# A change to a kernel

A Trainium2 kernel in raw Bass for eight cores. Each change is traced through the code before it is run; then its result is given, and at the end why.

## The inputs

From the reference program:

~~~python
kernel_name = 'mk_cond_seq_d2_seqx_r2_253ef5'
~~~

The reference program's inputs, by name, type and shape, before any split over the cores:

~~~text
x: float32 [4, 1024, 512]
itok_B_34_63: int32 [4]
fside_Bx16xSxS_0: float32 [4, 16, 1024, 1024]
condB_theta: float32 [4]
condB_phi: float32 [4]
mask_Bx1xSxS_bk0: bool [4, 1, 1024, 1024]
L0_cond_W_ada: float32 [512, 1024]
L0_cond_b_ada: float32 [1024]
L0_cond_Wq: float32 [512, 512]
L0_cond_bq: float32 [512]
L0_cond_Wk: float32 [512, 512]
L0_cond_bk: float32 [512]
L0_cond_Wv: float32 [512, 512]
L0_cond_bv: float32 [512]
L0_cond_Wo: float32 [512, 512]
L0_cond_bo: float32 [512]
L0_cond_W1: float32 [512, 2048]
L0_cond_b1: float32 [2048]
L0_cond_W2: float32 [2048, 512]
L0_cond_b2: float32 [512]
L0_cond_g2: float32 [512]
L0_cond_beta2: float32 [512]
~~~

## The kernel

This version passes the check below. Parts that the changes do not touch are left out, as marked.

~~~python
import math
import numpy as np
import concourse.bass as bass
from concourse import mybir
from concourse.alu_op_type import AluOpType as ALU
ACT = mybir.ActivationFunctionType
F32 = mybir.dt.float32
F32R = mybir.dt.float32r
BF16 = mybir.dt.bfloat16
U8 = mybir.dt.uint8
I32 = mybir.dt.int32
CORES = 8
P = 128
B, S, D, H, F = 4, 1024, 512, 16, 2048
SHARE = CORES // B
OWN = S // SHARE
CH = 512
NC = S // CH
DH = D // H
KT = D // P
FT = F // P
GH = P // DH
NG = H // GH
NT = OWN // P
NK = S // P
UNITS = NG * NT
STEPS = UNITS * GH
HALVES = 2 * UNITS
HALF = D // 2
TERMS = 3
RING = 13
PROJ = 1 + NC
PROJ_MM = TERMS * KT
EPS = 1e-5
MASKED = -1e30
RESCALE = 4000.0
TWO_PI = 2.0 * math.pi
SIN_MAX = 3.1415925
ROUND = 1.5 * 2.0 ** 23
GELU = 1.702
LAG = 2
NU = 4
WRING = 4
NCN = 4
ADA_W = DH
WARM_X, WARM_ADA, WARM_PROJ = 58, 6, 14
KB = 1024
PARAMS = (("freq", HALF // P), ("turns", 2), ("b_ada", 2 * KT), ("bq", NG), ("bk", NG), ("b1", FT), ("g2", KT), ("beta2", KT))
SPLIT = ((0, 0), (0, 1), (1, 0))
def wait_if(eng, sem, value):
    if value > 0:
        eng.wait_ge(sem, value)
class Memory:
    def __init__(self, nc):
        self.nc, self.at = nc, 0
        self.base = -(-nc.sbuf_base // 64) * 64
    def room(self, nbytes):
        start, self.at = self.at, self.at + -(-nbytes // 32) * 32
        return start
    def put(self, place, name, shape, dt=F32):
        return self.nc.alloc_sbuf_tensor_at(name, shape, dt, offset=self.base + place)
    def new(self, name, shape, dt=F32):
        size = int(np.prod(shape[1:])) * mybir.dt.size(dt)
        return self.put(self.room(size), name, shape, dt)
def build_program(nc, io):
    mem = Memory(nc)
    new, put = mem.new, mem.put
    ident = new("ident", [P, P])
    identr = new("identr", [P, P], F32R)
    small = {n: new(n, s, d) for n, s, d in (
        ("tok_i", [P, 1], I32), ("tim", [P, 1], F32), ("quo", [P, 1], F32), ("rem", [P, 1], F32),
        ("quo_hi", [P, 1], F32R), ("ang", [P, 2, 4], F32), ("turn", [P, 2, 4], F32), ("trig", [P, 2, 4], F32),
        ("scale1", [P, KT], F32), ("shift", [P, KT], F32),
        ("params", [P, io["params"].shape[1]], F32), ("bqs", [P, NG], F32), ("b1s", [P, FT], F32), ("nsin", [P, 2], F32),
        ("stats", [P, NK, 6], F32), ("mom", [P, NK, 2], F32), ("rstd", [P, NK], F32), ("nmr", [P, NK], F32),
        ("stats2", [P, NT, 6], F32), ("mom2", [P, NT, 2], F32), ("rstd2", [P, NT], F32),
        ("negmax", [P, STEPS], F32), ("half_max", [P, GH], F32), ("rowsum", [P, 2, GH], F32), ("rinv", [P, 2, GH], F32),
        ("eps", [P, 1], F32), ("poison", [P, NT], F32), ("rbT", [P, P], F32), ("cn", [P, NCN, P], F32),
        ("silu", [P, KT, ADA_W], F32), ("ada_row", [P, 2 * P], F32))}
    tok_i, tim, quo, rem, quo_hi, ang, turn_, trig = (small[n] for n in (
        "tok_i", "tim", "quo", "rem", "quo_hi", "ang", "turn", "trig"))
    scale1, shift, bqs, b1s, nsin, stats, mom, rstd, nmr = (small[n] for n in (
        "scale1", "shift", "bqs", "b1s", "nsin", "stats", "mom", "rstd", "nmr"))
    stats2, mom2, rstd2, silu, ada_row = (small[n] for n in ("stats2", "mom2", "rstd2", "silu", "ada_row"))
    eps, negmax, half_max, rowsum, rinv, poison, rbT, cn = (small[n] for n in (
        "eps", "negmax", "half_max", "rowsum", "rinv", "poison", "rbT", "cn"))
    params, at = {}, 0
# ... lines 88 to 90 left out
    freq, turns, bada, bq, bk, b1, g2, beta2 = (params[n] for n, _ in PARAMS)
# ... lines 92 to 94 left out
    at_probT, at_mask, at_c = mem.room(32 * KB), mem.room(8 * KB), mem.room(16 * KB)
    at_wqk, at_wraw, at_stage, at_bv = mem.room(8 * KB), mem.room(4 * KB), mem.room(4 * KB), mem.room(2 * KB)
# ... lines 97 to 101 left out
    vst = put(at_v, "vst", [P, NK, D])
    row = [put(at_ring + r * 4 * KB, f"row{r}", [P, S]) for r in range(RING)]
    probT = [put(at_probT + r * 16 * KB, f"probT{r}", [P, GH, NK, P]) for r in range(2)]
# ... lines 105 to 109 left out
    wv_raw = put(at_k[1], "wv_raw", [P, KT, D])
    mask8 = put(at_q + 4 * KB, "mask8", [P, NT, S], U8)
    wv = [put(at_c + p * 8 * KB, f"wv{p}", [P, KT, D], F32R) for p in range(2)]
    bv = put(at_bv, "bv", [P, D])
    wo_raw = put(at_x[1] + 8 * KB, "wo_raw", [P, KT, D])
    wo = [put(a, f"wo{p}", [P, KT, D], F32R) for p, a in enumerate((at_k[0], at_wqk))]
    bo, b2 = (put(at_wraw + i * 2 * KB, n, [P, D]) for i, n in enumerate(("bo", "b2")))
    x2 = put(at_mask, "x2", [P, NT, D])
    hn = put(at_stage, "hn", [P, D])
    hfull = put(at_stage + 2 * KB, "hfull", [P, KT, P])
    hT = [put(at_probT + p * 8 * KB, f"hT{p}", [P, KT, OWN], F32R) for p in range(2)]
    w_raw = [put(at_x[1] + r * 4 * KB, f"w_raw{r}", [P, 2, D]) for r in range(WRING)]
    w_part = [[put(a + p * 4 * KB, f"w_part{r}_{p}", [P, 2, D], F32R) for p in range(2)]
              for r, a in enumerate((at_ring, at_ring + 8 * KB, at_k[1], at_q))]
    at_u = at_ring + 16 * KB
    u = [[put(at_u + (2 * r + p) * 2 * KB, f"u{r}_{p}", [P, OWN], F32R) for p in range(2)] for r in range(NU)]
    sig = [put(at_u + (2 * NU + r) * 2 * KB, f"sig{r}", [P, OWN]) for r in range(2)]
    uf = [put(at_u + (2 * NU + 2 + r) * 2 * KB, f"uf{r}", [P, OWN]) for r in range(2)]
    out_sb = put(at_v, "out_sb", [P, NT, D])
    ps_s = [nc.alloc_psum_tensor(f"ps_s{j}", [P, CH], F32) for j in range(GH)]
    ps_pT = [nc.alloc_psum_tensor(f"ps_pT{r}", [P, CH], F32) for r in range(2)]
    ps_x, ps_ctx = (nc.alloc_psum_tensor(n, [P, CH], F32) for n in ("ps_x", "ps_ctx"))
# ... lines 132 to 155 left out
    rinv_done, rb_turned, rbT_out, pv_done, cn_done, c_hi, c_lo, poison_done = (sem(n) for n in (
        "rinv_done", "rb_turned", "rbT_out", "pv_done", "cn_done", "c_hi", "c_lo", "poison_done"))
    wo_hi, wo_lo, o_mm, x2_done, ln2_step, mom2_done, std2_done, hn_done = (sem(n) for n in (
        "wo_hi", "wo_lo", "o_mm", "x2_done", "ln2_step", "mom2_done", "std2_done", "hn_done"))
    hT_ready, h_aff, h_late, h_hi, h_lo = (sem(n) for n in ("hT_ready", "h_aff", "h_late", "h_hi", "h_lo"))
# ... lines 161 to 163 left out
    SC = 1.0 / math.sqrt(DH)
    EARLY = [("proj", 0), ("proj", 1), ("v", 0), ("v", 1), ("v", 2), ("v", 3), ("proj", 2)]
    TURN_AT = 4
    V_AT = {0: (5,), 1: (6, 7)}
    early_bank = {("proj", 0): ps_x, ("proj", 1): ps_ctx, ("v", 0): ps_x, ("v", 1): ps_ctx, ("v", 2): ps_x,
                  ("v", 3): ps_ctx, ("proj", 2): ps_x, ("v", 4): ps_ctx, ("v", 5): ps_x, ("v", 6): ps_ctx, ("v", 7): ps_x}
    PROJ_AT = {2: (3, 0, 12), 3: (4, 0, 6), 4: (4, 6, 12), 5: (5, 0, 6), 6: (5, 6, 12)}
    for a, first in ((2, 7), (3, 15)):
        for i, (start, n) in enumerate(((first, 2), (first + 2, 3), (first + 5, 3))):
            for k in range(n):
                PROJ_AT[start + k] = (PROJ * a + i, k * PROJ_MM // n, (k + 1) * PROJ_MM // n)
    WQ_AT, WK_AT = {4: 2, 12: 3}, {7: 2, 15: 3}
    POOL_WQK_AT = {1: (12, 12), 2: (22, 26), 3: (38, 43)}
    WO_AT, WO_LOAD_AT = 26, 23
    FIRST_O = UNITS - NT
    OUTPUT_AT = {2 * FIRST_O + 6: 0, 2 * FIRST_O + 8: 1}
    def on_act(s, half):
        return half == 0 or s % GH == 1
    def part_of(n, p):
        a, i = divmod(n, PROJ)
        return qp[a % 2][p][:] if i == 0 else kp[a % 2][p][:, (i - 1) * CH:i * CH]
    def bias_of(n):
        a, i = divmod(n, PROJ)
        return bqs[:, a:a + 1] if i == 0 else bk[:, a:a + 1]
    def proj_bank(n):
        return early_bank[("proj", n)][:] if n < PROJ else ps_x[:]
    def turned_unit(g):
        w = g // 2 - 1
        return w if 0 <= w < UNITS else None
    def weighted_unit(g):
        w = g // 2 - 2
        return w if 0 <= w < UNITS else None
    def finished_unit(g):
        w = (g - 5) // 2
        return w if g % 2 == 1 and 0 <= w < UNITS else None
    C_LAG = 6
    AHEAD = WRING - LAG + 1
    ROTATE_AT = range(4, 4 + 2 * NT, 2)
    EARLY_T = 2
    block = nc.Block()
    with block:
        @block.sync
        def _(sp):
            def load_x(i):
                c, r = divmod(i, NK // 4)
                sp.dma_start(xin[c][:, 2 * r:2 * r + 2, :], io["x"][:, 2 * i:2 * i + 2, :]).then_inc(x_loaded[i], 16)
            def load_wqk(a):
                if a:
                    sp.wait_ge(wq_lo, a)
                    sp.wait_ge(wk_lo, a)
                sp.dma_start(wqk_raw[:], io["wqk"][a]).then_inc(wqk_loaded, 16)
            def load_bias(s):
                un, j = divmod(s, GH)
                a, t = divmod(un, NT)
                if s >= RING:
                    sp.wait_ge(pT_ready, 2 * (s - RING + 1))
                sp.dma_start(row[s % RING][:], io["bias"][a * GH + j, t * P:(t + 1) * P, :]).then_inc(bias_loaded[s % RING], 16)
            def load_w(f):
                r = f % WRING
                if f >= WRING:
                    sp.wait_ge(w_lo, f - WRING + 1)
                elif r < 2:
                    sp.wait_ge(proj_mm, NG * PROJ)
                else:
                    sp.wait_ge(wo_lo, KT)
                sp.dma_start(w_raw[r][:], io["W12"][f]).then_inc(w_loaded[r], 16)
# ... lines 230 to 243 left out
            load_wqk(1)
            for s in range(GH, RING):
                load_bias(s)
            for g in range(HALVES):
                w = turned_unit(g)
                if w is not None:
                    for s in range(GH * w + 2 * (g % 2), GH * w + 2 * (g % 2) + 2):
                        if s + RING < STEPS:
                            load_bias(s + RING)
                if g in (2, 8):
                    load_wqk(2 if g == 2 else 3)
                if WO_LOAD_AT <= g < WO_LOAD_AT + KT:
                    i = g - WO_LOAD_AT
                    if i == 0:
                        sp.wait_ge(proj_mm, NG * PROJ)
                    sp.dma_start(wo_raw[:, i], io["Wo"][:, i]).then_inc(wo_loaded[i], 16)
                if g == WO_LOAD_AT + KT:
                    sp.wait_ge(wk_lo, NG)
                    sp.wait_ge(wq_lo, NG)
# ... lines 263 to 274 left out
        def _(pool):
            pool.memset(ident[:], 0.0).then_inc(ident_step, 1)
            pool.wait_ge(ident_step, 1)
            pool.affine_select(out=ident[:], in_=ident[:], compare_op=ALU.not_equal, fill=1.0, base=0,
                               pattern=[[-1, P]], channel_multiplier=1).then_inc(ident_step, 1)
            pool.wait_ge(ident_step, 2)
            pool.tensor_copy(identr[:], ident[:]).then_inc(ident_step, 1)
            def low_wk(a):
                pool.wait_ge(wk_hi, a + 1)
                pool.tensor_tensor(wqk[1][:, 1], wqk_raw[:, 1], wqk[0][:, 1].bitcast(F32), ALU.subtract).then_inc(wk_lo, 1)
            def low_wq(a):
                pool.wait_ge(wq_hi, a + 1)
                pool.tensor_tensor(wqk[1][:, 0], wqk_raw[:, 0], wqk[0][:, 0].bitcast(F32), ALU.subtract).then_inc(wq_lo, 1)
            def low_wo(kt):
                pool.wait_ge(wo_hi, kt + 1)
                pool.tensor_tensor(wo[1][:, kt], wo_raw[:, kt], wo[0][:, kt].bitcast(F32), ALU.subtract).then_inc(wo_lo, 1)
            def low_context(w):
                pool.wait_ge(c_hi, w + 1)
                a, t = divmod(w, NT)
                cols = slice(t * P, (t + 1) * P)
                pool.tensor_tensor(ctx[1][:, a, cols], cn[:, w % NCN, :], ctx[0][:, a, cols].bitcast(F32), ALU.subtract).then_inc(c_lo, 1)
            def low_w(f):
                r = f % WRING
                pool.wait_ge(w_hi, f + 1)
                pool.tensor_tensor(w_part[r][1][:], w_raw[r][:], w_part[r][0][:].bitcast(F32), ALU.subtract).then_inc(w_lo, 1)
            for kt in range(KT):
                pool.wait_ge(wv_hi, kt + 1)
                pool.tensor_tensor(wv[1][:, kt], wv_raw[:, kt], wv[0][:, kt].bitcast(F32), ALU.subtract).then_inc(wv_lo, 1)
            for s in range(STEPS):
                un, j = divmod(s, GH)
                if j == 0 and un < NT:
                    pool.wait_ge(mask_done, un + 1)
                pool.wait_ge(bias_loaded[s % RING], 16 * (s // RING + 1))
                pool.tensor_tensor(row[s % RING][:], row[s % RING][:], maskneg[:, un % NT, :], ALU.add).then_inc(mask_added, 1)
                if s == GH - 1:
                    pool.tensor_scalar(b1s[:], b1, GELU, None, ALU.mult).then_inc(b1s_done, 1)
                    pool.tensor_scalar(nsin[:], trig[:, 0, 2:4], -1.0, None, ALU.mult).then_inc(nsin_done, 1)
                for a, (first, second) in POOL_WQK_AT.items():
                    if s == first:
# ... lines 314 to 317 left out
                    low_context(un - C_LAG)
            for w in range(UNITS - C_LAG, FIRST_O):
                low_context(w)
            for kt in range(KT):
                low_wo(kt)
            low_context(UNITS - 4)
            low_context(UNITS - 3)
            low_w(0)
            low_context(UNITS - 2)
            low_w(1)
            low_context(UNITS - 1)
            low_w(2)
            low_w(3)
            for t in range(NT):
                pool.wait_ge(hn_done, t + 1)
                pool.wait_ge(rows_loaded, 16 * 2)
                pool.tensor_tensor(x2[:, t, :], x2[:, t, :], b2[:], ALU.add).then_inc(x2b_done, 1)
        @block.tensor
        def _(pe):
            def project(n, lo, hi):
                a, i = divmod(n, PROJ)
                c = max(i - 1, 0)
                if lo == 0:
                    pe.wait_ge(wk_lo if i else wq_lo, a + 1)
                todo = [(kt, x, y) for kt in range(KT) for x, y in SPLIT]
                for m in range(lo, hi):
                    kt, x, y = todo[m]
                    if n < PROJ and m % TERMS == 0:
                        pe.wait_ge(x_lo, c * KT + kt + 1)
                    mm = pe.matmul(proj_bank(n), wqk[x][:, min(i, 1), kt, :], xT[c][y][:, kt, :], start=(m == 0), stop=(m == len(todo) - 1))
                if hi == len(todo):
                    mm.then_inc(proj_mm, 1)
            def values_of(i):
                c, r = divmod(i, NK // 2)
                for kt in range(KT):
                    if i == 0:
                        pe.wait_ge(wv_lo, kt + 1)
                    for x, y in SPLIT:
                        mm = pe.matmul(early_bank[("v", i)][:], xT[c][x][:, kt, r * P:(r + 1) * P], wv[y][:, kt, :],
                                       start=(kt == 0 and x + y == 0), stop=(kt == KT - 1 and x == 1))
                mm.then_inc(v_mm, 1)
            def turn_own(first):
                for r in range(first, first + 2):
                    pe.wait_ge(xn_own, r + 1)
                    for kt in range(KT):
                        tr = pe.transpose(ps_s[kt][:, r * P:(r + 1) * P], xin[0][:, r, kt * P:(kt + 1) * P], ident[:])
                        if r == NK // 2 - 1:
                            tr.then_inc(xT_ready, 1)
            def turn_other():
                for kt in range(KT):
                    pe.wait_ge(xfull_done, kt + 1)
                    for r in range(NK // 2):
                        if kt == 0:
                            pe.wait_ge(xn_other, r + 1)
                        tr = pe.transpose(ps_s[kt][:, r * P:(r + 1) * P], xin[1][:, r, kt * P:(kt + 1) * P], ident[:])
                    tr.then_inc(xT_ready, 1)
            def scores(g):
                un, half = divmod(g, 2)
# ... lines 376 to 380 left out
                else:
                    pe.wait_ge(max_done if half == 0 else half_done, GH * (un if half == 0 else un + 1))
                qcols, kcols = slice(t * P, (t + 1) * P), slice(half * CH, (half + 1) * CH)
                for n, (x, y) in enumerate(SPLIT):
                    for j in range(GH):
                        rows = slice(j * DH, (j + 1) * DH)
                        mm = pe.matmul(ps_s[j][:], qp[a % 2][x][rows, qcols], kp[a % 2][y][rows, kcols], start=(n == 0), stop=(n == TERMS - 1))
                mm.then_inc(qk_done, 1)
            def turn(s):
                pe.wait_ge(exp_done, s + 1)
                for half in range(2):
                    wait_if(pe, pT_out[half], s)
                    for m in range(NK // 2):
                        kt = half * (NK // 2) + m
                        tr = pe.transpose(ps_pT[half][:, m * P:(m + 1) * P], row[s % RING][:, kt * P:(kt + 1) * P], ident[:])
                    tr.then_inc(pT_ready, 1)
            def turn_rb(w):
                pe.wait_ge(rinv_done, w + 1)
                if w == 0:
                    pe.wait_ge(v_done, NK)
                wait_if(pe, cn_done, w)
                for j in range(GH):
                    tr = pe.matmul(ps_ctx[j * DH:(j + 1) * DH, P:2 * P], rinv[:, w % 2, j:j + 1].to_broadcast([P, DH]), ident[:], start=True, stop=True)
                    tr.then_inc(rb_turned, 1)
            def context(w, tiles):
                a = w // NT
                if 0 in tiles:
                    pe.wait_ge(pT_out[0], GH * (w + 1))
                    pe.wait_ge(v_done, NK)
                    pe.wait_ge(rbT_out, w + 1)
                if NK // 2 in tiles:
                    pe.wait_ge(pT_out[1], GH * (w + 1))
                for kt in tiles:
                    for j in range(GH):
                        cols = slice((a * GH + j) * DH, (a * GH + j + 1) * DH)
                        mm = pe.matmul(ps_ctx[j * DH:(j + 1) * DH, 0:P], vst[:, kt, cols], probT[w % 2][:, j, kt, :],
                                       start=(kt == 0), stop=(kt == NK - 1))
                if NK - 1 in tiles:
                    mm.then_inc(pv_done, 1)
            def output(t):
                if t == 0:
                    pe.wait_ge(proj_lo, PROJ * NG)
                elif t == 2:
                    for half in range(2):
                        pe.wait_ge(pT_out[half], STEPS)
                else:
                    pe.wait_ge(x2_done, t - (t > 2))
                for kt in range(KT):
                    for part in range(2):
                        pe.matmul(ps_o[t][:, kt * P:(kt + 1) * P], xT[0][part][:, kt, t * P:(t + 1) * P], identr[:],
                                  start=(kt == 0 and part == 0), stop=False, skip_group_check=True)
                pe.wait_ge(wo_lo, KT)
                pe.wait_ge(c_lo, FIRST_O + t + 1)
                for kt in range(KT):
                    for x, y in SPLIT:
                        mm = pe.matmul(ps_o[t][:], ctx[x][:, kt, t * P:(t + 1) * P], wo[y][:, kt, :], start=False,
                                       stop=(kt == KT - 1 and x == 1), skip_group_check=True)
                mm.then_inc(o_mm, 1)
            def turn_h(t):
                pe.wait_ge(hn_done, t + 1)
                pe.wait_ge(max_done, STEPS)
                for kt in range(KT):
                    tr = pe.transpose(ps_s[t][:, kt * P:(kt + 1) * P], hn[:, kt * P:(kt + 1) * P], ident[:])
                tr.then_inc(hT_ready, 1)
            def keep_warm(n):
                for _ in range(n):
                    pe.transpose(ps_pT[0][:, 0:P], ident[:], ident[:])
# ... lines 448 to 451 left out
            for kt in range(KT):
# ... lines 453 to 457 left out
                for m in range(NG):
                    mm = pe.matmul(ps_x[m * ADA_W:(m + 1) * ADA_W, 0:quarter], silu[:, kt, :],
                                   ada[:, kt, m * quarter:(m + 1) * quarter], start=(kt == 0), stop=(kt == KT - 1))
            mm.then_inc(ada_mm, 1)
            pe.wait_ge(ada_copied, 1)
            for m in range(2):
                tr = pe.transpose(ps_ctx[:, m * P:(m + 1) * P], ada_row[:, m * P:(m + 1) * P], ident[:])
            tr.then_inc(ada_turned, 1)
            keep_warm(WARM_PROJ)
            pe.wait_ge(ada_done, 1)
# ... lines 468 to 482 left out
            for g in range(HALVES + 2):
# ... lines 484 to 500 left out
                    turn(GH * w1 + 2 * half + 1)
                if g in PROJ_AT:
                    n, lo, hi = PROJ_AT[g]
                    if lo == 0:
                        if n == PROJ:
                            pe.wait_ge(v_done, NK)
                        pe.wait_ge(proj_lo, n)
                    project(n, lo, hi)
                if g in OUTPUT_AT:
                    output(OUTPUT_AT[g])
                if g == HALVES:
                    turn_h(0)
            def hidden(f, lo, hi):
                r, cols = f % WRING, slice(lo * P, hi * P)
                if lo == 0:
                    pe.wait_ge(w_lo, f + 1)
                    wait_if(pe, u_done, f - len(ps_u) + 1)
                if lo == 0 and f < len(ps_u):
                    pe.wait_ge(*((pT_out[1], STEPS), (cn_done, UNITS), (x2_done, NT - 1), (x2_done, NT))[f])
                pe.wait_ge(h_lo, hi)
                for kt in range(KT):
                    for x, y in SPLIT:
                        mm = pe.matmul(ps_u[f % len(ps_u)][:, cols], w_part[r][x][:, 0, kt * P:(kt + 1) * P], hT[y][:, kt, cols],
                                       start=(kt == 0 and x + y == 0), stop=(kt == KT - 1 and x == 1))
                if hi == NT:
                    mm.then_inc(u_mm, 1)
            def second(f, t):
                if t == 0:
                    pe.wait_ge(u_lo, f + 1)
                for x, y in SPLIT:
                    mm = pe.matmul(ps_s[t][:], u[f % NU][x][:, t * P:(t + 1) * P], w_part[f % WRING][y][:, 1, :],
                                   start=(f == 0 and x + y == 0), stop=(f == FT - 1 and x == 1))
                mm.then_inc(y_mm, 1)
            turn_h(1)
            turn_rb(UNITS - 1)
            output(2)
            context(UNITS - 1, range(NK))
            hidden(0, 0, EARLY_T)
            hidden(1, 0, EARLY_T)
            turn_h(2)
            output(3)
            hidden(2, 0, EARLY_T)
            hidden(3, 0, EARLY_T)
            turn_h(3)
            for f in range(len(ps_u)):
                hidden(f, EARLY_T, NT)
                if f >= LAG:
                    for t in range(NT):
                        second(f - LAG, t)
            for f in range(len(ps_u), FT - 1):
                hidden(f, 0, NT)
                for t in range(NT if f < FT - 2 else NT // 2):
                    second(f - LAG, t)
# ... lines 554 to 559 left out
        def copy_out(eng, do, s, half):
            un, j = divmod(s, GH)
            eng.wait_ge(pT_ready, 2 * s + half + 1)
            wait_if(eng, pv_done, un - 1)
            do(probT[un % 2][:, j, half * (NK // 2):(half + 1) * (NK // 2), :],
               ps_pT[half][:].rearrange("p (m q) -> p m q", q=P)).then_inc(pT_out[half], 1)
        @block.vector
        def _(dve):
            steps = [0]
            def link(ins):
                steps[0] += 1
                ins.then_inc(cond_step, 1)
                dve.wait_ge(cond_step, steps[0])
            dve.memset(eps[:], EPS).then_inc(eps_set, 1)
            dve.wait_ge(cond_loaded, 16 * 2)
            for half in range(2):
# ... lines 576 to 596 left out
            def ln_link(ins):
                lns[0] += 1
                ins.then_inc(ln_step, 1)
                dve.wait_ge(ln_step, lns[0])
# ... lines 601 to 623 left out
            def parts_own(kt):
                dve.wait_ge(xfull_done, kt + 1)
                dve.tensor_copy(xT[0][0][:, kt, :], xfull[kt % 2][:]).then_inc(x_hi, 1)
                dve.wait_ge(x_hi, kt + 1)
                dve.tensor_tensor(xT[0][1][:, kt, :], xfull[kt % 2][:], xT[0][0][:, kt, :].bitcast(F32), ALU.subtract).then_inc(x_lo, 1)
            def low_other(kt):
                dve.wait_ge(x_hi, KT + kt + 1)
                dve.tensor_tensor(xT[1][1][:, kt, :], ps_s[kt][:], xT[1][0][:, kt, :].bitcast(F32), ALU.subtract).then_inc(x_lo, 1)
            def low_wq(a):
                dve.wait_ge(wq_hi, a + 1)
                dve.tensor_tensor(wqk[1][:, 0], wqk_raw[:, 0], wqk[0][:, 0].bitcast(F32), ALU.subtract).then_inc(wq_lo, 1)
            def low_wk(a):
                dve.wait_ge(wk_hi, a + 1)
                dve.tensor_tensor(wqk[1][:, 1], wqk_raw[:, 1], wqk[0][:, 1].bitcast(F32), ALU.subtract).then_inc(wk_lo, 1)
            def low_w(f):
                r = f % WRING
                dve.wait_ge(w_hi, f + 1)
                dve.tensor_tensor(w_part[r][1][:], w_raw[r][:], w_part[r][0][:].bitcast(F32), ALU.subtract).then_inc(w_lo, 1)
            def low_proj(n):
                dve.wait_ge(proj_hi, n + 1)
                dve.scalar_tensor_tensor(out=part_of(n, 1), in0=proj_bank(n), scalar=bias_of(n), in1=part_of(n, 0).bitcast(F32),
                                         op0=ALU.add, op1=ALU.subtract).then_inc(proj_lo, 1)
            def add_bv(i):
                dve.wait_ge(v_mm, i + 1)
                if i == 0:
                    dve.wait_ge(bv_loaded, 16)
                dve.tensor_tensor(vst[:, i, :], early_bank[("v", i)][:], bv[:], ALU.add).then_inc(v_done, 1)
# ... lines 651 to 655 left out
            dve.wait_ge(silu_done, 2)
            dve.tensor_tensor(turn_[:], trig[:], turn_[:], ALU.mult).then_inc(silu_done, 1)
            dve.wait_ge(silu_done, 3)
            for half in range(2):
# ... lines 660 to 663 left out
            normalise_x(1)
            dve.tensor_scalar(bqs[:], bq, SC, None, ALU.mult).then_inc(bqs_done, 1)
            dve.wait_ge(ada_mm, 1)
            dve.tensor_copy(ada_row[:], ps_x[:, 0:2 * P]).then_inc(ada_copied, 1)
            dve.wait_ge(ada_turned, 1)
            ada_out = ps_ctx[:, 0:2 * P].rearrange("p (m j r) -> p j m r", m=2, r=ADA_W)[:, :, :, 0]
            def pairs(x):
                return x.rearrange("p (j m) -> p j m", m=2)
# ... lines 672 to 692 left out
            def softmax_in(g, j):
                un, half = divmod(g, 2)
                s = GH * un + j
                keys = slice(half * CH, (half + 1) * CH)
                dve.wait_ge(qk_done, g + 1)
                if half == 0:
                    dve.wait_ge(mask_added, s + 1)
                    dve.tensor_tensor_reduce(row[s % RING][:, keys], ps_s[j][:], row[s % RING][:, keys], -1.0, 3.0e38, ALU.add,
                                             ALU.min, half_max[:, j:j + 1]).then_inc(half_done, 1)
                else:
                    dve.wait_ge(half_done, s + 1)
                    dve.tensor_tensor_reduce(row[s % RING][:, keys], ps_s[j][:], row[s % RING][:, keys], -1.0, half_max[:, j:j + 1], ALU.add,
                                             ALU.min, negmax[:, s:s + 1]).then_inc(max_done, 1)
            def inverse(w):
                dve.wait_ge(exp_done, GH * (w + 1))
                wait_if(dve, rb_turned, GH * (w - 1))
                dve.reciprocal(rinv[:, w % 2, :], rowsum[:, w % 2, :]).then_inc(rinv_done, 1)
            def finish_context(w):
                dve.wait_ge(pv_done, w + 1)
                dve.wait_ge(rbT_out, w + 1)
                wait_if(dve, c_lo, w - NCN + 1)
                dve.tensor_tensor(cn[:, w % NCN, :], ps_ctx[:, 0:P], rbT[:], ALU.mult).then_inc(cn_done, 1)
            def out_of(s, half):
                if not on_act(s, half):
                    copy_out(dve, dve.tensor_copy, s, half)
            lns2 = [0]
            def ln2_link(ins):
                lns2[0] += 1
                ins.then_inc(ln2_step, 1)
                dve.wait_ge(ln2_step, lns2[0])
            def residual(t):
                dve.wait_ge(o_mm, t + 1)
                dve.wait_ge(rows_loaded, 16 * 2)
                dve.wait_ge(mask_added, STEPS)
                if t == 0:
                    first_head = negmax[:, 0:GH * NT].rearrange("p (t j) -> p t j", j=GH)[:, :, 0]
                    dve.tensor_scalar(poison[:], first_head, -MASKED, 0.0, ALU.mult, ALU.mult).then_inc(poison_done, 1)
                    dve.wait_ge(poison_done, 1)
                dve.scalar_tensor_tensor(out=x2[:, t, :], in0=ps_o[t][:], scalar=poison[:, t:t + 1], in1=bo[:], op0=ALU.add, op1=ALU.add
                                         ).then_inc(x2_done, 1)
                dve.wait_ge(x2_done, t + 1)
                ln2_link(dve.bn_stats(stats2[:, t, :], x2[:, t, :]))
                dve.bn_aggr(mom2[:, t, :], stats2[:, t, :]).then_inc(mom2_done, 1)
            def normalise_h(t):
                dve.wait_ge(std2_done, t + 1)
                ln2_link(dve.reciprocal(rstd2[:, t:t + 1], rstd2[:, t:t + 1]))
                wait_if(dve, hT_ready, t)
                dve.tensor_scalar(hn[:], x2[:, t, :], mom2[:, t, 0:1], rstd2[:, t:t + 1], ALU.subtract, ALU.mult).then_inc(hn_done, 1)
            def low_h(t):
                dve.wait_ge(h_hi, t + 1)
                cols = slice(t * P, (t + 1) * P)
                dve.tensor_tensor(hT[1][:, :, cols], hfull[:], hT[0][:, :, cols].bitcast(F32), ALU.subtract).then_inc(h_lo, 1)
            def affine_h(t):
                dve.wait_ge(hT_ready, t + 1)
                for kt in range(KT):
                    dve.tensor_scalar(hfull[:, kt, :], ps_s[t][:, kt * P:(kt + 1) * P], g2[:, kt:kt + 1], beta2[:, kt:kt + 1],
                                      ALU.mult, ALU.add).then_inc(h_late, 1)
            for g in range(HALVES):
                w1, w3 = turned_unit(g), finished_unit(g)
                half = g % 2
                if g == 0:
                    add_bv(4)
                if g == 2:
                    add_bv(7)
                softmax_in(g, 0)
                softmax_in(g, 1)
                if w1 is not None:
                    out_of(GH * w1 + 2 * half, 1)
                    if half == 1:
                        inverse(w1)
                softmax_in(g, 2)
                softmax_in(g, 3)
                if g < 2:
                    add_bv(5 + g)
                if w1 is not None:
                    out_of(GH * w1 + 2 * half + 1, 1)
                if w3 is not None:
                    finish_context(w3)
                if g in PROJ_AT and PROJ_AT[g][2] == PROJ_MM:
                    low_proj(PROJ_AT[g][0])
                if g == HALVES - 1:
                    residual(0)
            out_of(STEPS - 4, 1)
            out_of(STEPS - 3, 1)
            inverse(UNITS - 1)
            normalise_h(0)
            residual(1)
            out_of(STEPS - 2, 1)
            out_of(STEPS - 1, 1)
            finish_context(UNITS - 2)
            low_h(0)
            normalise_h(1)
            residual(2)
            low_h(1)
            finish_context(UNITS - 1)
            normalise_h(2)
            low_h(2)
            residual(3)
            normalise_h(3)
            affine_h(3)
            low_h(3)
            def add_sine(t, yv, ov, m, e):
                sn = (trig[:, 0, 2 + m:3 + m], nsin[:, m:m + 1])[e]
                return dve.scalar_tensor_tensor(out=ov[:, :, m, e], in0=yv[:, :, m, 1 - e], scalar=sn,
                                                in1=ov[:, :, m, e], op0=ALU.mult, op1=ALU.add)
            def rotate_residual(t):
                dve.wait_ge(cos_done, t + 1)
                dve.wait_ge(nsin_done, 1)
                yv, ov = (x[:, t, :].rearrange("p (g m e) -> p g m e", m=2, e=2) for x in (x2, out_sb))
                for m in range(2):
                    for e in range(2):
                        last = add_sine(t, yv, ov, m, e)
                last.then_inc(rot_done, 1)
            for f in range(FT):
# ... lines 807 to 810 left out
                dve.scalar_tensor_tensor(out=uf[f % 2][:], in0=ps_u[f % len(ps_u)][:], scalar=b1[:, f:f + 1], in1=sig[f % 2][:],
                                         op0=ALU.add, op1=ALU.mult).then_inc(u_done, 1)
                dve.wait_ge(u_hi, f + 1)
                dve.tensor_tensor(u[f % NU][1][:], uf[f % 2][:], u[f % NU][0][:].bitcast(F32), ALU.subtract).then_inc(u_lo, 1)
                if WRING <= f + AHEAD < FT:
                    low_w(f + AHEAD)
            def finish(t):
# ... lines 818 to 821 left out
                for m in range(2):
                    dve.scalar_tensor_tensor(out=ov[:, :, m, :], in0=yv[:, :, m, :], scalar=trig[:, 1, 2 + m:3 + m],
                                             in1=ov[:, :, m, :], op0=ALU.mult, op1=ALU.add).then_inc(y_done, 1)
                for m in range(2):
                    dve.wait_ge(y_done, 2 * t + m + 1)
# ... lines 827 to 832 left out
        def _(act):
            def root_x(i):
                act.wait_ge(mom_done, i + 1)
                act.activation(rstd[:, 2 * i:2 * i + 2], mom[:, 2 * i:2 * i + 2, 1], ACT.Sqrt, bias=eps[:, 0:1]).then_inc(std_done, 1)
            def high_wq(a):
                act.wait_ge(wqk_loaded, 16 * (a + 1))
                wait_if(act, proj_mm, PROJ * (a - 1) + 1 if a else 0)
                act.activation(wqk_raw[:, 0], wqk_raw[:, 0], ACT.Copy, scale=SC).then_inc(wq_scaled, 1)
                act.wait_ge(wq_scaled, a + 1)
                act.copy(wqk[0][:, 0], wqk_raw[:, 0]).then_inc(wq_hi, 1)
            def high_wk(a):
                act.wait_ge(wqk_loaded, 16 * (a + 1))
                wait_if(act, proj_mm, PROJ * a)
                act.copy(wqk[0][:, 1], wqk_raw[:, 1]).then_inc(wk_hi, 1)
            def high_proj(n):
                act.wait_ge(proj_mm, n + 1)
                if n == 0:
                    act.wait_ge(bqs_done, 1)
                if n == PROJ + 1:
                    act.wait_ge(wv_lo, KT)
                act.activation(part_of(n, 0), proj_bank(n), ACT.Identity, bias=bias_of(n)).then_inc(proj_hi, 1)
            def turn_mask(t):
                if t == 0:
                    act.wait_ge(mask_loaded, 16)
                act.activation(maskneg[:, t, :], mask8[:, t, :], ACT.Copy, scale=MASKED).then_inc(mask_done, 1)
            def normal_x(m):
                act.wait_ge(nmr_done, m - NK // 2 + 1)
                act.activation(xin[1][:, m - NK // 2, :], xin[1][:, m - NK // 2, :], ACT.Identity,
                               scale=rstd[:, m:m + 1], bias=nmr[:, m:m + 1]).then_inc(xn_other, 1)
            def full_own(kt):
                act.wait_ge(xT_ready, kt + 1)
                wait_if(act, x_lo, kt - 1)
                act.activation(xfull[kt % 2][:], ps_s[kt][:], ACT.Identity, scale=scale1[:, kt:kt + 1], bias=shift[:, kt:kt + 1]
                               ).then_inc(xfull_done, 1)
            def parts_other(kt):
                act.wait_ge(xT_ready, KT + kt + 1)
                act.activation(ps_s[kt][:], ps_s[kt][:], ACT.Identity, scale=scale1[:, kt:kt + 1], bias=shift[:, kt:kt + 1]
                               ).then_inc(xfull_done, 1)
                act.wait_ge(xfull_done, KT + kt + 1)
                act.copy(xT[1][0][:, kt, :], ps_s[kt][:]).then_inc(x_hi, 1)
            act.wait_ge(ang_ready, 1)
            act.activation(trig[:], ang[:], ACT.Sin).then_inc(sin_done, 1)
# ... lines 875 to 886 left out
            for kt in range(KT):
                act.copy(wv[0][:, kt], wv_raw[:, kt]).then_inc(wv_hi, 1)
            root_x(2)
            root_x(3)
# ... lines 891 to 902 left out
            def exponential(s):
                un, j = divmod(s, GH)
                act.wait_ge(max_done, s + 1)
                if j == 0:
                    wait_if(act, rinv_done, un - 1)
                act.activation(row[s % RING][:], row[s % RING][:], ACT.Exp, scale=-1.0, bias=negmax[:, s:s + 1],
                               accum_out=rowsum[:, un % 2, j:j + 1]).then_inc(exp_done, 1)
            def out_of(s):
                for half in range(2):
                    if on_act(s, half):
                        copy_out(act, act.copy, s, half)
            def rb_out(w):
                act.wait_ge(rb_turned, GH * (w + 1))
                wait_if(act, cn_done, w)
                act.copy(rbT[:], ps_ctx[:, P:2 * P]).then_inc(rbT_out, 1)
            def high_context(w):
                a, t = divmod(w, NT)
                act.wait_ge(cn_done, w + 1)
                if w == 0:
                    act.wait_ge(v_mm, NK)
                act.copy(ctx[0][:, a, t * P:(t + 1) * P], cn[:, w % NCN, :]).then_inc(c_hi, 1)
            def high_wo(i):
                act.wait_ge(wo_loaded[i], 16)
                act.wait_ge(qk_done, 2 * (UNITS - NT))
                act.wait_ge(proj_mm, NG * PROJ)
                act.copy(wo[0][:, i], wo_raw[:, i]).then_inc(wo_hi, 1)
            def split_w(f):
                r = f % WRING
                act.wait_ge(w_loaded[r], 16 * (f // WRING + 1))
                if f >= WRING:
                    act.wait_ge(y_mm, NT * (f - WRING + 1))
                elif r < 2:
                    act.wait_ge(pT_ready, 2 * (RING * (STEPS // RING) + 2 * (r + 1)))
                else:
                    act.wait_ge(qk_done, HALVES)
                act.copy(w_part[r][0][:], w_raw[r][:]).then_inc(w_hi, 1)
            def root_h(t):
                act.wait_ge(mom2_done, t + 1)
                act.activation(rstd2[:, t:t + 1], mom2[:, t, 1:2], ACT.Sqrt, bias=eps[:, 0:1]).then_inc(std2_done, 1)
            def affine_h(t):
                act.wait_ge(hT_ready, t + 1)
                wait_if(act, h_lo, t)
                for kt in range(KT):
                    aff = act.activation(hfull[:, kt, :], ps_s[t][:, kt * P:(kt + 1) * P], ACT.Identity,
                                         scale=g2[:, kt:kt + 1], bias=beta2[:, kt:kt + 1])
                aff.then_inc(h_aff, 1)
            def high_h(t):
                if t < NT - 1:
                    act.wait_ge(h_aff, t + 1)
                if t == 0:
                    act.wait_ge(pv_done, UNITS - 1)
                act.copy(hT[0][:, :, t * P:(t + 1) * P], hfull[:]).then_inc(h_hi, 1)
            for g in range(HALVES):
                half = g % 2
                w0, w1 = g // 2, turned_unit(g)
                if half == 0 and w1 is not None:
                    exponential(GH * w1 + 2)
                    if weighted_unit(g) is not None:
                        rb_out(weighted_unit(g))
                    out_of(GH * w1)
                    if finished_unit(g - 1) is not None:
# ... lines 964 to 981 left out
            exponential(STEPS - 2)
            rb_out(UNITS - 2)
            high_context(UNITS - 3)
            out_of(STEPS - 4)
            exponential(STEPS - 1)
            out_of(STEPS - 3)
            root_h(0)
            split_w(0)
            out_of(STEPS - 2)
            out_of(STEPS - 1)
            high_context(UNITS - 2)
            affine_h(0)
            high_h(0)
            root_h(1)
            rb_out(UNITS - 1)
            split_w(1)
            affine_h(1)
            high_h(1)
            high_context(UNITS - 1)
            split_w(2)
            root_h(2)
            affine_h(2)
            high_h(2)
            split_w(3)
            root_h(3)
            act.wait_ge(h_late, KT)
            high_h(3)
            act.activation(quo[:], eps[:], ACT.Sigmoid)
            act.wait_ge(b1s_done, 1)
            def cosines(t):
                act.wait_ge(x2b_done, t + 1)
                act.wait_ge(pv_done, UNITS)
                for m in range(2):
                    mul = act.activation(out_sb[:, t, :].rearrange("p (g m e) -> p g m e", m=2, e=2)[:, :, m, :],
                                         x2[:, t, :].rearrange("p (g m e) -> p g m e", m=2, e=2)[:, :, m, :], ACT.Copy,
                                         scale=trig[:, 1, 2 + m:3 + m])
                mul.then_inc(cos_done, 1)
            for f in range(FT):
# ... lines 1020 to 1025 left out
                wait_if(act, y_mm, NT * (f - NU + 1))
                act.copy(u[f % NU][0][:], uf[f % 2][:]).then_inc(u_hi, 1)
                if WRING <= f + AHEAD < FT:
                    split_w(f + AHEAD)
def kernel(**inputs):
# ... lines 1031 to 1034 left out
    def by_unit(a):
        return np.ascontiguousarray(a.reshape(-1, P).T)
    def by_row(a):
        return np.ascontiguousarray(a.reshape(-1, P, a.shape[1]).transpose(1, 0, 2))
# ... lines 1039 to 1049 left out
        def params(b):
            turns = np.repeat(np.concatenate([ins["condB_theta"][b:b + 1], ins["condB_phi"][b:b + 1]])[None, :], P, axis=0)
            return np.ascontiguousarray(np.concatenate(
                [by_unit(freq), turns] + [by_unit(ins[f"L0_cond_{n}"]) for n, _ in PARAMS[2:]], axis=1))
        def own_first(a, axis):
            return np.ascontiguousarray(np.roll(a, -h * OWN, axis=axis))
# ... lines 1056 to 1059 left out
    io = {n: nc.dram_tensor(f"in_{n}", a.shape, mybir.dt.from_np(a.dtype), kind="ExternalInput").ap() for n, a in arrays[0].items()}
    io["out"] = nc.dram_tensor("out", [OWN, D], F32, kind="ExternalOutput").ap()
# ... lines 1062 to 1069 left out
~~~

## The check

Each version is built for the chip and then run in the instruction-level simulator with its race detector on. The run must end, and the outputs must be finite and agree with the reference within bounds. A version can fail by a data race, a semaphore race, a deadlock, NaN or inf, wrong values, a read of memory that it has not written, or a refusal by the build. The simulator fills memory that was never written with NaN and refuses most reads of bytes that still belong to an earlier tile.

## Change 1, to the kernel above

~~~diff
--- before.py
+++ after.py
@@ -75,7 +75,7 @@
         ("stats", [P, NK, 6], F32), ("mom", [P, NK, 2], F32), ("rstd", [P, NK], F32), ("nmr", [P, NK], F32),
         ("stats2", [P, NT, 6], F32), ("mom2", [P, NT, 2], F32), ("rstd2", [P, NT], F32),
         ("negmax", [P, STEPS], F32), ("half_max", [P, GH], F32), ("rowsum", [P, 2, GH], F32), ("rinv", [P, 2, GH], F32),
-        ("eps", [P, 1], F32), ("poison", [P, NT], F32), ("rbT", [P, P], F32), ("cn", [P, NCN, P], F32),
+        ("eps", [P, 1], F32), ("poison", [P, NT], F32), ("rbT", [P, 2, P], F32), ("cn", [P, NCN, P], F32),
         ("silu", [P, KT, ADA_W], F32), ("ada_row", [P, 2 * P], F32))}
     tok_i, tim, quo, rem, quo_hi, ang, turn_, trig = (small[n] for n in (
         "tok_i", "tim", "quo", "rem", "quo_hi", "ang", "turn", "trig"))
@@ -116,7 +116,7 @@
     bo, b2 = (put(at_wraw + i * 2 * KB, n, [P, D]) for i, n in enumerate(("bo", "b2")))
     x2 = put(at_mask, "x2", [P, NT, D])
     hn = put(at_stage, "hn", [P, D])
-    hfull = put(at_stage + 2 * KB, "hfull", [P, KT, P])
+    hfull = [put(a, f"hfull{r}", [P, KT, P]) for r, a in enumerate((at_stage + 2 * KB, at_probT + 16 * KB))]
     hT = [put(at_probT + p * 8 * KB, f"hT{p}", [P, KT, OWN], F32R) for p in range(2)]
     w_raw = [put(at_x[1] + r * 4 * KB, f"w_raw{r}", [P, 2, D]) for r in range(WRING)]
     w_part = [[put(a + p * 4 * KB, f"w_part{r}_{p}", [P, 2, D], F32R) for p in range(2)]
@@ -173,10 +173,14 @@
             for k in range(n):
                 PROJ_AT[start + k] = (PROJ * a + i, k * PROJ_MM // n, (k + 1) * PROJ_MM // n)
     WQ_AT, WK_AT = {4: 2, 12: 3}, {7: 2, 15: 3}
-    POOL_WQK_AT = {1: (12, 12), 2: (22, 26), 3: (38, 43)}
+    POOL_WQK_AT = {1: (9, 11), 2: (18, 22), 3: (34, 39)}
     WO_AT, WO_LOAD_AT = 26, 23
     FIRST_O = UNITS - NT
     OUTPUT_AT = {2 * FIRST_O + 6: 0, 2 * FIRST_O + 8: 1}
+    def ctx_cols(w):
+        return slice(w % 2 * 2 * P, w % 2 * 2 * P + P)
+    def rb_cols(w):
+        return slice(w % 2 * 2 * P + P, w % 2 * 2 * P + 2 * P)
     def on_act(s, half):
         return half == 0 or s % GH == 1
     def part_of(n, p):
@@ -250,7 +254,7 @@
                     for s in range(GH * w + 2 * (g % 2), GH * w + 2 * (g % 2) + 2):
                         if s + RING < STEPS:
                             load_bias(s + RING)
-                if g in (2, 8):
+                if g in (2, 10):
                     load_wqk(2 if g == 2 else 3)
                 if WO_LOAD_AT <= g < WO_LOAD_AT + KT:
                     i = g - WO_LOAD_AT
@@ -324,10 +328,11 @@
             low_context(UNITS - 3)
             low_w(0)
             low_context(UNITS - 2)
+            low_context(UNITS - 1)
             low_w(1)
-            low_context(UNITS - 1)
             low_w(2)
             low_w(3)
+            pool.wait_ge(h_lo, NT)
             for t in range(NT):
                 pool.wait_ge(hn_done, t + 1)
                 pool.wait_ge(rows_loaded, 16 * 2)
@@ -398,26 +403,26 @@
                 pe.wait_ge(rinv_done, w + 1)
                 if w == 0:
                     pe.wait_ge(v_done, NK)
-                wait_if(pe, cn_done, w)
+                wait_if(pe, rbT_out, w - 1)
                 for j in range(GH):
-                    tr = pe.matmul(ps_ctx[j * DH:(j + 1) * DH, P:2 * P], rinv[:, w % 2, j:j + 1].to_broadcast([P, DH]), ident[:], start=True, stop=True)
+                    tr = pe.matmul(ps_ctx[j * DH:(j + 1) * DH, rb_cols(w)], rinv[:, w % 2, j:j + 1].to_broadcast([P, DH]), ident[:], start=True, stop=True)
                     tr.then_inc(rb_turned, 1)
             def context(w, tiles):
                 a = w // NT
                 if 0 in tiles:
                     pe.wait_ge(pT_out[0], GH * (w + 1))
                     pe.wait_ge(v_done, NK)
-                    pe.wait_ge(rbT_out, w + 1)
+                    wait_if(pe, cn_done, w - 1)
                 if NK // 2 in tiles:
                     pe.wait_ge(pT_out[1], GH * (w + 1))
                 for kt in tiles:
                     for j in range(GH):
                         cols = slice((a * GH + j) * DH, (a * GH + j + 1) * DH)
-                        mm = pe.matmul(ps_ctx[j * DH:(j + 1) * DH, 0:P], vst[:, kt, cols], probT[w % 2][:, j, kt, :],
+                        mm = pe.matmul(ps_ctx[j * DH:(j + 1) * DH, ctx_cols(w)], vst[:, kt, cols], probT[w % 2][:, j, kt, :],
                                        start=(kt == 0), stop=(kt == NK - 1))
                 if NK - 1 in tiles:
                     mm.then_inc(pv_done, 1)
-            def output(t):
+            def output_x(t):
                 if t == 0:
                     pe.wait_ge(proj_lo, PROJ * NG)
                 elif t == 2:
@@ -429,6 +434,7 @@
                     for part in range(2):
                         pe.matmul(ps_o[t][:, kt * P:(kt + 1) * P], xT[0][part][:, kt, t * P:(t + 1) * P], identr[:],
                                   start=(kt == 0 and part == 0), stop=False, skip_group_check=True)
+            def output(t):
                 pe.wait_ge(wo_lo, KT)
                 pe.wait_ge(c_lo, FIRST_O + t + 1)
                 for kt in range(KT):
@@ -507,6 +513,7 @@
                         pe.wait_ge(proj_lo, n)
                     project(n, lo, hi)
                 if g in OUTPUT_AT:
+                    output_x(OUTPUT_AT[g])
                     output(OUTPUT_AT[g])
                 if g == HALVES:
                     turn_h(0)
@@ -531,17 +538,19 @@
                     mm = pe.matmul(ps_s[t][:], u[f % NU][x][:, t * P:(t + 1) * P], w_part[f % WRING][y][:, 1, :],
                                    start=(f == 0 and x + y == 0), stop=(f == FT - 1 and x == 1))
                 mm.then_inc(y_mm, 1)
+            turn_rb(UNITS - 1)
+            output_x(2)
+            context(UNITS - 1, range(NK))
             turn_h(1)
-            turn_rb(UNITS - 1)
             output(2)
-            context(UNITS - 1, range(NK))
+            output_x(3)
+            output(3)
+            turn_h(2)
             hidden(0, 0, EARLY_T)
             hidden(1, 0, EARLY_T)
-            turn_h(2)
-            output(3)
+            turn_h(3)
             hidden(2, 0, EARLY_T)
             hidden(3, 0, EARLY_T)
-            turn_h(3)
             for f in range(len(ps_u)):
                 hidden(f, EARLY_T, NT)
                 if f >= LAG:
@@ -711,7 +720,7 @@
                 dve.wait_ge(pv_done, w + 1)
                 dve.wait_ge(rbT_out, w + 1)
                 wait_if(dve, c_lo, w - NCN + 1)
-                dve.tensor_tensor(cn[:, w % NCN, :], ps_ctx[:, 0:P], rbT[:], ALU.mult).then_inc(cn_done, 1)
+                dve.tensor_tensor(cn[:, w % NCN, :], ps_ctx[:, ctx_cols(w)], rbT[:, w % 2, :], ALU.mult).then_inc(cn_done, 1)
             def out_of(s, half):
                 if not on_act(s, half):
                     copy_out(dve, dve.tensor_copy, s, half)
@@ -741,11 +750,11 @@
             def low_h(t):
                 dve.wait_ge(h_hi, t + 1)
                 cols = slice(t * P, (t + 1) * P)
-                dve.tensor_tensor(hT[1][:, :, cols], hfull[:], hT[0][:, :, cols].bitcast(F32), ALU.subtract).then_inc(h_lo, 1)
+                dve.tensor_tensor(hT[1][:, :, cols], hfull[t % 2][:], hT[0][:, :, cols].bitcast(F32), ALU.subtract).then_inc(h_lo, 1)
             def affine_h(t):
                 dve.wait_ge(hT_ready, t + 1)
                 for kt in range(KT):
-                    dve.tensor_scalar(hfull[:, kt, :], ps_s[t][:, kt * P:(kt + 1) * P], g2[:, kt:kt + 1], beta2[:, kt:kt + 1],
+                    dve.tensor_scalar(hfull[t % 2][:, kt, :], ps_s[t][:, kt * P:(kt + 1) * P], g2[:, kt:kt + 1], beta2[:, kt:kt + 1],
                                       ALU.mult, ALU.add).then_inc(h_late, 1)
             for g in range(HALVES):
                 w1, w3 = turned_unit(g), finished_unit(g)
@@ -778,17 +787,17 @@
             normalise_h(0)
             residual(1)
             out_of(STEPS - 2, 1)
+            finish_context(UNITS - 2)
             out_of(STEPS - 1, 1)
-            finish_context(UNITS - 2)
+            normalise_h(1)
             low_h(0)
-            normalise_h(1)
+            finish_context(UNITS - 1)
+            low_h(1)
             residual(2)
-            low_h(1)
-            finish_context(UNITS - 1)
             normalise_h(2)
-            low_h(2)
             residual(3)
             normalise_h(3)
+            low_h(2)
             affine_h(3)
             low_h(3)
             def add_sine(t, yv, ov, m, e):
@@ -913,8 +922,8 @@
                         copy_out(act, act.copy, s, half)
             def rb_out(w):
                 act.wait_ge(rb_turned, GH * (w + 1))
-                wait_if(act, cn_done, w)
-                act.copy(rbT[:], ps_ctx[:, P:2 * P]).then_inc(rbT_out, 1)
+                wait_if(act, cn_done, w - 1)
+                act.copy(rbT[:, w % 2, :], ps_ctx[:, rb_cols(w)]).then_inc(rbT_out, 1)
             def high_context(w):
                 a, t = divmod(w, NT)
                 act.wait_ge(cn_done, w + 1)
@@ -941,9 +950,11 @@
                 act.activation(rstd2[:, t:t + 1], mom2[:, t, 1:2], ACT.Sqrt, bias=eps[:, 0:1]).then_inc(std2_done, 1)
             def affine_h(t):
                 act.wait_ge(hT_ready, t + 1)
-                wait_if(act, h_lo, t)
+                wait_if(act, h_lo, t - 1)
+                if t == 1:
+                    act.wait_ge(pv_done, UNITS)
                 for kt in range(KT):
-                    aff = act.activation(hfull[:, kt, :], ps_s[t][:, kt * P:(kt + 1) * P], ACT.Identity,
+                    aff = act.activation(hfull[t % 2][:, kt, :], ps_s[t][:, kt * P:(kt + 1) * P], ACT.Identity,
                                          scale=g2[:, kt:kt + 1], bias=beta2[:, kt:kt + 1])
                 aff.then_inc(h_aff, 1)
             def high_h(t):
@@ -951,7 +962,7 @@
                     act.wait_ge(h_aff, t + 1)
                 if t == 0:
                     act.wait_ge(pv_done, UNITS - 1)
-                act.copy(hT[0][:, :, t * P:(t + 1) * P], hfull[:]).then_inc(h_hi, 1)
+                act.copy(hT[0][:, :, t * P:(t + 1) * P], hfull[t % 2][:]).then_inc(h_hi, 1)
             for g in range(HALVES):
                 half = g % 2
                 w0, w1 = g // 2, turned_unit(g)
@@ -988,22 +999,22 @@
             root_h(0)
             split_w(0)
             out_of(STEPS - 2)
+            high_context(UNITS - 2)
             out_of(STEPS - 1)
-            high_context(UNITS - 2)
+            root_h(1)
+            rb_out(UNITS - 1)
             affine_h(0)
             high_h(0)
-            root_h(1)
-            rb_out(UNITS - 1)
             split_w(1)
+            high_context(UNITS - 1)
             affine_h(1)
             high_h(1)
-            high_context(UNITS - 1)
             split_w(2)
+            split_w(3)
             root_h(2)
             affine_h(2)
+            root_h(3)
             high_h(2)
-            split_w(3)
-            root_h(3)
             act.wait_ge(h_late, KT)
             high_h(3)
             act.activation(quo[:], eps[:], ACT.Sigmoid)
~~~

### Trace

1. Hunks in order.
- `rbT` becomes `[P, 2, P]`, 512 B more per partition.
- `hfull` becomes two buffers; the second lies at `at_probT + 16 * KB`.
- `POOL_WQK_AT` moves earlier. `ctx_cols` and `rb_cols` are new column ranges of `ps_ctx`.
- `load_wqk(3)` moves from g 8 to g 10.
- Pool: `low_context(UNITS - 1)` goes before `low_w(1)`; `pool.wait_ge(h_lo, NT)` is added.
- `turn_rb` waits for `rbT_out` w-1 in place of `cn_done` w. `context` waits for `cn_done` w-1 in place of `rbT_out` w+1.
- `output` is split into `output_x` and `output`, and the PE tail is reordered.
- `finish_context`, `rb_out`, `low_h`, `affine_h` and `high_h` take parity slots, `rb_out` and ACT's `affine_h` with looser waits. The DVE and ACT tails are reordered.

2. Constants: DH = 32, GH = 4, NG = 4, NT = 4, UNITS = 16, STEPS = 64, HALVES = 32, NK = 8, FIRST_O = 12.

3. Column ranges. w = 0 gives ctx 0:128 and rb 128:256. w = 1 gives ctx 256:384 and rb 384:512. w = 15 equals w = 1. `ps_ctx` is `[P, 512]` F32, 2 KiB, exactly one bank. All four ranges are disjoint in bytes but share that bank, and each is written in all four quadrants (j*32 partitions).

4. By address, is each slot protected? `turn_rb(w)` overwrites the columns that `rb_out(w-2)` read, and `rbT_out >= w-1` covers that. `context(w)` overwrites the columns read by `finish_context(w-2)`, covered by `cn_done >= w-1`. `rbT[:, w % 2]` is rewritten after `cn_done >= w-1`, when finish w-2 has read it. The byte hazards close.

5. `has_written` bits. `turn_rb` has `start=True` and clears the bits of the whole bank in its quadrant. A `turn_rb(w+1)` between two parts of `context(w)` would break the sum. In the tail, `turn_rb(UNITS - 1)` comes before `context(UNITS - 1, range(NK))`, and only `output_x(2)` lies between. The main-loop calls are in left-out lines (484 to 500), so their order is not judged here. Cleared bits leave data intact, so a finished ctx or rb block stays readable.

6. Are the engines still apart on the `ps_ctx` bank? The Trainium skill's PSUM page says that two different engines in the same bank and quadrant at once collide, even at disjoint columns and even read against read. Before the change, `turn_rb(w)` waited for `cn_done` w, so DVE was done. `context(w)` waited for `rbT_out` w+1, so ACT was done. `finish_context(w)` waited for both `pv_done` and `rbT_out`. Every pair was ordered. Two of those waits are now gone.

7. Unit 15 by hand, PE against ACT. PE issues `turn_rb(15)`, `output_x(2)`, then `context(15)`, which waits for `pT_out[0] >= 64`, `v_done >= 8`, `cn_done >= 14` and `pT_out[1] >= 64`. ACT supplies the last `pT_out[0]` in `out_of(STEPS - 1)`; DVE supplies the last `pT_out[1]`. ACT then runs `root_h(1)` and only then `rb_out(15)`: `act.copy(rbT[:, w % 2, :], ps_ctx[:, rb_cols(w)])`. Its waits are `rb_turned >= 64` and `cn_done >= 14`. Neither mentions `pv_done`, and context has no wait for `rbT_out` 16. So PE may write ps_ctx 256:384 while ACT reads 384:512, all partitions, same bank. No semaphore path joins the copy and those matmuls. `output_x(2)` waits for `pT_out` 64 only, which gives no order against `rb_out`.

8. PE against DVE. `finish_context(14)` reads ps_ctx 0:128 after `pv_done >= 15`. PE's next access to that bank, `turn_rb(15)`, waits for `rinv_done >= 16` and `rbT_out >= 14`. DVE issues `inverse(15)` before `normalise_h(0)`, `residual(1)`, `out_of(62)` and `finish_context(14)`, so `rinv_done` 16 says nothing of that read. With `cn_done >= w` gone, a second unordered pair exists. The following `context(15)` needs only `cn_done >= 14`, so it does not wait for finish 14 either; its later `pT_out[1]` wait for 64 comes from DVE's `out_of(63)` after finish 14, but tiles 0 and up wait for this too because `range(NK)` includes 4. `turn_rb(15)` has no such cover.

9. A middle unit, w = 5: `rb_out(5)` on ACT waits for `cn_done >= 4`, while `finish_context(4)` on DVE, which raises `cn_done` to 5, waits for `pv_done` 5 and `rbT_out` 5. Nothing orders these two reads of one bank. Both are reads, and the page counts that pair as a collision too.

10. `hfull[1]` lies in the first 2 KiB of `probT[1]`. `context(15)` is its last reader, and `affine_h(1)` waits for `pv_done, UNITS`. `hT` uses only the lower 16 KB. For t = 2, `h_lo >= 1` frees slot 0. For t = 3, DVE writes slot 1 after its own `low_h(1)`, which had waited for `h_hi` 2, and after its wait for `hT_ready` 4, which `turn_h(3)` gives behind PE's wait for `h_lo` 2. These close.

11. Deadlock in the tail? ACT `high_context(14)` needs `cn_done` 15; DVE `finish_context(14)` needs `pv_done` 15 and comes before `out_of(63)`. PE's `turn(63)` needs `exp_done` 64 from `exponential(STEPS - 1)` and `pT_out` 63 from the `out_of(62)` calls, which all precede these. `high_context(15)` needs `finish_context(15)`, which follows `low_h(0)`; that needs `high_h(0)`, earlier on ACT. PE `output(2)` needs `c_lo` 15, and Pool gives it after `low_w(0)`. `output(3)` needs `c_lo` 16, before `low_w(1)` on Pool. `normalise_h(3)` needs `root_h(3)`, placed after `affine_h(2)`; `turn_h(2)` supplies that. Pool's `h_lo` 4 is fed without `x2b_done`. No cycle appears.

12. Weights. Pool at s = 34 and 39 waits for highs placed at g 12 and 15, which need rows up to 31 only; s = 18 and 22 against g 4 and 7 need rows up to 15. The a = 1 highs are in left-out lines. `load_wqk(3)` waits for `wq_lo` and `wk_lo` 3, given at s 18 and 22, no obstacle.

13. Weighing: addresses, slots and progress hold as far as printed. The removed bank exclusion on `ps_ctx` does not: PE writes against ACT reads, PE writes against DVE reads, and ACT reads against DVE reads are unordered. This is met in the steady loop, before any output is compared. The forecast is a PSUM bank conflict reported by the race detector; the remaining doubt is whether the detector works by bank or only by bytes.

Verdict before the run: it fails with a data race (chance of passing: 15 in 100).

### Result

The version failed with a data race.

~~~text
PsumBankConflict: PSUM bank conflict (core 0): Activation READ(ps_ctx) and the earlier PE WRITE(ps_ctx) both use PSUM bank 7, partitions 0-31, and nothing orders them: the earlier instruction is PE instruction #393 and engine Activation is only synchronized with PE instructions through #380.
Prior Instruction I-1047 :  PE Matmult out=[dt.float32@ps_ctx_set:[[512, 32], [1, 128]]] in=[dt.float32@probT0_111_set+128:[[4096, 128], [1, 128]], dt.float32@vst_97_set+512:[[4096, 128], [1, 32]]] start_tensor_calc=False stop_tensor_calc=False tile_size=(128, 32) tile_position=(0, 0) 
Current Instruction I-4561 : ACT TensorCopy wait:S[rb_turned]>=4 out=[dt.float32@rbT_78_set:[[256, 128], [1, 128]]] in=[dt.float32@ps_ctx_set+128:[[512, 128], [1, 128]]]  update:S[rbT_out]++1
~~~

## Trying a fix

Step 7 found this pair. Here it is unit 0: `rb_turned`>=4 marks `rb_out(0)` reading ps_ctx+128, and PE #393 is a `context(0)` matmul from probT0 in bank 7. Restoring `rbT_out` w+1 in `context` and `cn_done` w in `turn_rb` also mends steps 8 and 9.

~~~diff
--- before.py
+++ after.py
@@ -404,5 +404,5 @@
                 if w == 0:
                     pe.wait_ge(v_done, NK)
-                wait_if(pe, rbT_out, w - 1)
+                wait_if(pe, cn_done, w)
                 for j in range(GH):
                     tr = pe.matmul(ps_ctx[j * DH:(j + 1) * DH, rb_cols(w)], rinv[:, w % 2, j:j + 1].to_broadcast([P, DH]), ident[:], start=True, stop=True)
@@ -413,5 +413,5 @@
                     pe.wait_ge(pT_out[0], GH * (w + 1))
                     pe.wait_ge(v_done, NK)
-                    wait_if(pe, cn_done, w - 1)
+                    pe.wait_ge(rbT_out, w + 1)
                 if NK // 2 in tiles:
                     pe.wait_ge(pT_out[1], GH * (w + 1))
~~~

PE, ACT and DVE again take turns on the bank: `turn_rb(w)` follows `finish_context(w-1)`, and `context(w)` follows `rb_out(w)`. The `rb_turned` wait carries the first order to ACT. Parity slots stay. In the tail, `finish_context(14)` needs only earlier work, and `rb_out(15)` precedes `affine_h(0)`, so no cycle appears. The remaining risk is a hidden second fault in the moved weight splits or the reordered tail. Chance of passing: 88 in 100.

The patched version passed the check.

The run confirms that the two restored waits remove the reported conflict and that no further fault showed; the patched version was not run on a chip. The patch cures the fault by ordering the engines on the bank. It gives up the overlap of neighbouring units on `ps_ctx`, so the parity columns and `rbT` slots stay but bring no concurrency there. Neither wait was tested alone, so the `turn_rb` one is not proven by a message.

## Why change 1 failed

The deciding rule is in the message and in the Trainium skill's PSUM page: accesses of two engines to one bank and quadrant must be ordered, reads included, even at disjoint columns. Before the change, `rbT_out` w+1 kept `context(w)` behind ACT's copy, and `cn_done` w kept `turn_rb(w)` behind DVE's read. On a chip an overlap raises `PSUM_COLLISION` and spoils the read, by the same page; no chip was run.

The trace in hindsight. The forecast of the trace was right. Step 6 decided it by naming the two removed waits and the bank rule. Step 7 worked the pair at unit 15; the run met it at unit 0.

One statement in step 8 does not hold: `context(15)` "does not wait for finish 14 either". It waits for `pT_out[1]` 64 before any of its tiles, and DVE's `out_of(STEPS - 1, 1)` gives the last count after `finish_context(UNITS - 2)`; the end of the same sentence half concedes this. Its `turn_rb(15)` pair stands.

The start of the steady loop rests partly on left-out PE lines. The result settles the doubt of step 13: the detector works by bank. The DVE pairs of steps 8 and 9 were not reported; the patched version orders both.

To carry over. When a change splits one PSUM bank into parity column ranges and loosens waits, list every pair of accesses by two engines that share a quadrant of that bank and find a chain of waits that orders each, from the first unit, where `wait_if` is empty; disjoint columns order nothing.
